# A change to a kernel

A Trainium2 kernel in Tile for eight cores. Each change is traced through the code before it is run; then its result is given, and at the end why.

## The inputs

From the reference program:

~~~python
kernel_name = 'mk_flamingo_gated_d1_seqx_r4_c52141'
~~~

The reference program's inputs, by name, type and shape, before any split over the cores:

~~~text
x: bfloat16 [8, 256, 512]
ctx_512: bfloat16 [8, 256, 128]
g_xattn: bfloat16 [1]
g_ffn: bfloat16 [1]
L0_ffn_gate_w: bfloat16 [1408, 512]
L0_ffn_up_w: bfloat16 [1408, 512]
L0_ffn_down_w: bfloat16 [512, 1408]
L0_ffn_gate_s: bfloat16 [1408]
L0_ffn_up_s: bfloat16 [1408]
L0_ffn_down_s: bfloat16 [512]
~~~

## The kernel

This version passes the check below.

~~~python
import concourse.bass as bass
from concourse import mybir
from concourse.libnrt import (
    PhysicalAddress,
    get_dma_mask_from_physical,
    logical_to_physical_core_id,
)
F32 = mybir.dt.float32
BF16 = mybir.dt.bfloat16
ALU = mybir.AluOpType
AF = mybir.ActivationFunctionType
ENG = mybir.EngineType
BRANCH = (ENG.PE, ENG.Activation, ENG.DVE, ENG.Pool, ENG.SP)
N_CORES = 8
GROUPS = [list(range(N_CORES))]
EPS = 1e-5
NT = 11
K_NORM2 = 170.0
def input_shard_spec():
    cores = ("core_a", "core_b", "hbm")
    return {
        "x": (cores, None, None),
        "ctx_512": (cores, None, None),
    }
def kernel(tc, ins, outs):
    nc = tc.nc
    x, ctx = ins["x"], ins["ctx_512"]
    gw, uw, dw = ins["L0_ffn_gate_w"], ins["L0_ffn_up_w"], ins["L0_ffn_down_w"]
    gs, us, ds = ins["L0_ffn_gate_s"], ins["L0_ffn_up_s"], ins["L0_ffn_down_s"]
    out = outs[0]
    with (
        tc.tile_pool(name="one", bufs=1) as one,
        tc.tile_pool(name="work", bufs=2) as work,
        tc.tile_pool(name="small", bufs=4) as small,
        tc.tile_pool(name="pp", bufs=3) as pp,
        tc.tile_pool(name="psc", bufs=2, space=bass.MemoryType.PSUM) as psc,
        tc.tile_pool(name="pgu", bufs=2, space=bass.MemoryType.PSUM) as pgu,
        tc.tile_pool(name="pm", bufs=2, space=bass.MemoryType.PSUM) as pm,
    ):
        x_sb = one.tile([128, 2, 512], BF16, name="x_sb")
        ctx_sb = one.tile([128, 2, 8, 16], BF16, name="ctx_sb")
        s_rows = one.tile([2 * NT, 128], BF16, name="s_rows")
        s_col = one.tile([128, 2 * NT], F32, name="s_col")
        ds_row = one.tile([128, 512], BF16, name="ds_row")
        ds_tg = one.tile([128, 512], BF16, name="ds_tg")
        g_t = one.tile([128, 4, NT * 128], BF16, name="g_t")
        u_t = one.tile([128, 4, NT * 128], BF16, name="u_t")
        d_t = one.tile([128, NT, 512], BF16, name="d_t")
        d_s = one.tile([128, NT, 512], BF16, name="d_s")
        g_in = one.tile([128, 2], BF16, name="g_in")
        tg_x = one.tile([128, 1], F32, name="tg_x")
        sq = one.tile([128, 16, 16], F32, name="sq")
        norm2 = one.tile([128, 16], F32, name="norm2")
        too_long = one.tile([128, 16], BF16, name="too_long")
        flag = one.tile([1, 1], mybir.dt.int32, name="flag")
        tg = one.tile([128, 2], F32, name="tg")
        ones = one.tile([128, 128], BF16, name="ones")
        ident = one.tile([128, 128], BF16, name="ident")
        eps = one.tile([128, 1], F32, name="eps")
        neg_half = one.tile([128, 1], F32, name="neg_half")
        v_aug = one.tile([128, 2, 8, 17], BF16, name="v_aug")
        knat = one.tile([128, 2, 4 * 272], BF16, name="knat")
        km = one.tile([128, 4, 2, 2, 128], BF16, name="km")
        recv = [
            one.tile([128, 8, n], BF16, name=f"recv{i}") for i, n in enumerate((512, 256, 256))
        ]
        class LayerNorm:
            def __init__(self, name, chunks):
                self.name, self.chunks = name, chunks
                self.st = small.tile([128, chunks, 6], F32, name=f"st_{name}", tag="st")
            def stats(self, i, src):
                nc.vector.bn_stats(self.st[:, i], src)
            def aggregate(self):
                self.mv = small.tile([128, 2], F32, name=f"mv_{self.name}", tag="mv")
                self.rs = small.tile([128, 1], F32, name=f"rs_{self.name}", tag="rs")
                nc.vector.bn_aggr(self.mv[:], self.st[:])
            def rstd(self):
                ve = small.tile([128, 1], F32, name=f"ve_{self.name}", tag="ve")
                nc.vector.tensor_scalar(ve[:], self.mv[:, 1:2], EPS, None, ALU.add)
                nc.gpsimd.tensor_tensor(self.rs[:], ve[:], neg_half[:], ALU.pow)
            def rstd_act(self):
                ln = small.tile([128, 1], F32, name=f"ln_{self.name}", tag="ve")
                nc.scalar.activation(ln[:], self.mv[:, 1:2], AF.Ln, bias=eps[:])
                nc.scalar.activation(self.rs[:], ln[:], AF.Exp, scale=-0.5)
            def apply(self, dst, src):
                nc.vector.tensor_scalar(
                    dst, src, self.mv[:, 0:1], self.rs[:, 0:1], ALU.subtract, ALU.mult
                )
        kps, qt = {}, {}
        def bank(shape, dtype, name):
            whole = pm.tile([128, 512 if dtype == F32 else 1024], dtype, name=name, tag="m")
            n = 1
            for d in shape[1:]:
                n *= d
            flat = whole[0 : shape[0], 0:n]
            if len(shape) == 2:
                return flat
            dims = "abcd"[: len(shape) - 1]
            sizes = {d: e for d, e in zip(dims[1:], shape[2:])}
            return flat.rearrange(f"p ({' '.join(dims)}) -> p {' '.join(dims)}", **sizes)
        def keys_transposed(half):
            kps[half] = bank([128, 2, 2, 2, 128], BF16, f"kps{half}")
            for j in range(2):
                for h in range(2):
                    for t in range(2):
                        lo = 128 * (2 * (2 * half + j) + h)
                        nc.tensor.transpose(
                            kps[half][:, j, h, t], knat[:, t, lo : lo + 128], ident[:]
                        )
        sc_of, p_of, pv_of, x1_of, ln_of = {}, {}, {}, {}, {}
        def unit(i):
            return i // 8, (i % 8) // 2, i % 2
        def first_scores():
            sc_of[0] = psc.tile([128, 2, 2, 2, 128], F32, name="sc0", tag="sc")
            for n in range(2):
                for h in range(2):
                    nc.tensor.matmul(
                        sc_of[0][:, n, h], lhsT=km[:, 0, h, 0],
                        rhs=qt[0][:, 2 * n : 2 * n + 2], start=True, stop=True,
                    )
        def first_exponent():
            p_of[0] = pp.tile([128, 2, 4, 128], BF16, name="p0", tag="p")
            for n in range(2):
                nc.scalar.activation(
                    p_of[0][:, :, 2 * n : 2 * n + 2], sc_of[0][:, n], AF.Exp, scale=0.25
                )
        def scores(i):
            s, j, t = unit(i)
            sc_of[i] = psc.tile([128, 2, 4, 128], F32, name=f"sc{i}", tag="sc")
            for h in range(2):
                rows = slice(64 * h, 64 * (h + 1)) if i >= 11 else slice(0, 128)
                nc.tensor.matmul(
                    sc_of[i][:, h], lhsT=km[rows, j, h, t], rhs=qt[s][rows], start=True, stop=True
                )
        def exponent(i):
            p_of[i] = pp.tile([128, 2, 4, 128], BF16, name=f"p{i}", tag="p")
            nc.scalar.activation(p_of[i][:], sc_of[i][:], AF.Exp, scale=0.25)
        def values(i):
            s, j, t = unit(i)
            if t == 0:
                pv_of[s, j] = bank([128, 8, 17], F32, f"pv{s}{j}")
            for h in range(2):
                for g in range(4):
                    nc.tensor.matmul(
                        pv_of[s, j][:, 4 * h + g], lhsT=p_of[i][:, h, g],
                        rhs=v_aug[:, t, j + 4 * h], start=t == 0 and h == 0 and g == 0,
                        stop=t == 1, skip_group_check=True,
                    )
        def pair(t, j):
            return t.rearrange("p (h j e) -> p h j e", h=2, j=4)[:, :, j]
        def finalize(s, j):
            pv = pv_of[s, j]
            if j == 0:
                x1_of[s] = one.tile([128, 512], BF16, name=f"x1_{s}")
                ln_of[s] = LayerNorm(f"f{s}", 4)
            rec = small.tile([128, 8, 1], F32, name=f"rec{s}{j}", tag="rec")
            nc.vector.reciprocal(rec[:], pv[:, :, 16:17])
            at = work.tile([128, 8, 16], BF16, name=f"at{s}{j}", tag="at")
            nc.vector.tensor_tensor(
                at[:], pv[:, :, 0:16], rec[:].to_broadcast([128, 8, 16]), ALU.mult
            )
            nc.vector.scalar_tensor_tensor(
                pair(x1_of[s][:], j), at[:].rearrange("p (h g) d -> p h (g d)", h=2), tg_x[:],
                pair(x_sb[:, s], j), ALU.mult, ALU.add,
            )
            pair_stats(s, j)
        def pair_stats(s, j):
            ln_of[s].stats(j, pair(x1_of[s][:], j))
        def subtract_max():
            pv = bank([128, 2, 17], F32, "pvx")
            with tc.For_i(0, 4, name="pairs") as j:
                for s, h, g0 in [(s, h, g0) for s in range(2) for h in range(2) for g0 in (0, 2)]:
                    sn = pgu.tile([128, 2, 256], F32, name=f"sn{s}{h}{g0}", tag="gu")
                    for n in range(2):
                        nc.tensor.matmul(
                            sn[:, n], lhsT=qt[s][:, g0 + n],
                            rhs=km[:, bass.ds(j, 1), h].rearrange("p c t k -> p (c t k)"),
                            start=True, stop=True,
                        )
                    top = small.tile([128, 2], F32, name=f"top{s}{h}{g0}", tag="top")
                    nc.vector.tensor_reduce(
                        out=top[:], in_=sn[:], axis=mybir.AxisListType.X, op=ALU.max
                    )
                    bias = small.tile([128, 2], F32, name=f"bias{s}{h}{g0}", tag="bias")
                    nc.vector.tensor_scalar(bias[:], top[:], -0.25, None, ALU.mult)
                    pn = work.tile([128, 2, 256], BF16, name=f"pn{s}{h}{g0}", tag="pn")
                    for n in range(2):
                        nc.scalar.activation(
                            pn[:, n], sn[:, n], AF.Exp, bias=bias[:, n : n + 1], scale=0.25
                        )
                    pt_ps = pgu.tile([128, 2, 2, 128], BF16, name=f"pt_ps{s}{h}{g0}", tag="gu")
                    for n in range(2):
                        for t in range(2):
                            nc.tensor.transpose(
                                pt_ps[:, n, t], pn[:, n, 128 * t : 128 * (t + 1)], ident[:]
                            )
                    pt = work.tile([128, 2, 2, 128], BF16, name=f"pt{s}{h}{g0}", tag="pt")
                    nc.vector.tensor_copy(pt[:], pt_ps[:])
                    for n in range(2):
                        for t in range(2):
                            nc.tensor.matmul(
                                pv[:, n], lhsT=pt[:, n, t],
                                rhs=v_aug[:, t, bass.ds(j + 4 * h, 1)].rearrange("p c e -> p (c e)"),
                                start=t == 0, stop=t == 1,
                            )
                    rec = small.tile([128, 2, 1], F32, name=f"recx{s}{h}{g0}", tag="recx")
                    nc.vector.reciprocal(rec[:], pv[:, :, 16:17])
                    at = work.tile([128, 2, 16], F32, name=f"atx{s}{h}{g0}", tag="atx")
                    nc.vector.tensor_tensor(
                        at[:], pv[:, :, 0:16], rec[:].to_broadcast([128, 2, 16]), ALU.mult
                    )
                    cols = x_sb[:, s, bass.ds(64 * j + (256 * h + 16 * g0), 32)]
                    nc.vector.scalar_tensor_tensor(
                        cols, at[:].rearrange("p h d -> p (h d)"), tg[:, 0:1], cols,
                        ALU.mult, ALU.add,
                    )
            zeros = [(sc_of[i][:].rearrange("p h g q -> p (h g q)"), 1024) for i in (8, 9)]
            zeros.append((qt[1][:].rearrange("p g q -> p (g q)"), 512))
            for dst, n in zeros:
                nc.scalar.activation(
                    dst, x_sb[:].rearrange("p s e -> p (s e)")[:, 0:n], AF.Copy, scale=0.0
                )
            nc.vector.memset(tg_x[:], 0.0)
            for j in range(4):
                nc.vector.tensor_copy(pair(x1_of[0][:], j), pair(x_sb[:, 0], j))
                pair_stats(0, j)
        zq = {}
        def queries_apply(s):
            zq[s] = work.tile([128, 4, 8, 16], BF16, name=f"zq{s}", tag="zq")
            src = x_sb[:, s].rearrange("p (c g d) -> p c g d", c=8, g=4)
            dst = zq[s][:].rearrange("p g c d -> p c g d")
            for g in (slice(0, 2), slice(2, 4)) if s == 0 else (slice(0, 4),):
                lns[s].apply(dst[:, :, g], src[:, :, g])
        def queries_transpose(s):
            qt[s] = one.tile([128, 4, 128], BF16, name=f"qt{s}")
            n = 2 if s == 0 else 4
            for g0 in range(0, 4, n):
                ps = pgu.tile([128, n, 128], BF16, name=f"qps{s}{g0}", tag="gu")
                for g in range(n):
                    nc.tensor.transpose(
                        ps[:, g], zq[s][:, g0 + g].rearrange("p c d -> p (c d)"), ident[:]
                    )
                nc.vector.tensor_copy(qt[s][:, g0 : g0 + n], ps[:])
        with tc.manual_schedule():
            nc.sync.dma_start(out=x_sb[:, 0], in_=x[0, 0:128, :])
            nc.scalar.dma_start(
                out=ctx_sb[:], in_=ctx[0].rearrange("(t p) (k d) -> p t k d", p=128, d=16)
            )
            nc.vector.memset(ones[:], 1.0)
            nc.vector.memset(eps[:], EPS)
            nc.vector.memset(neg_half[:], -0.5)
            nc.sync.dma_start(out=x_sb[:, 1], in_=x[0, 128:256, :])
            nc.scalar.preload_act_table_set("natural_log_exp_and_others")
            warm = small.tile([128, 1], F32, name="warm", tag="warm")
            nc.scalar.activation(warm[:], eps[:], AF.Ln)
            for i in range(3):
                lo, hi = 512 * i, min(512 * (i + 1), NT * 128)
                k0, k1 = 4 * i, min(4 * (i + 1), NT)
                nc.sync.dma_start_transpose(
                    out=d_t[:, k0:k1], in_=dw[:, 128 * k0 : 128 * k1]
                )
                for src, dst in ((gw, g_t), (uw, u_t)):
                    nc.sync.dma_start_transpose(out=dst[:, :, lo:hi], in_=src[lo:hi, :])
            nc.gpsimd.affine_select(
                out=ident[:], in_=ones[:], pattern=[[-1, 128]], compare_op=ALU.is_equal,
                fill=0.0, base=0, channel_multiplier=1,
            )
            for i, name in enumerate(("g_xattn", "g_ffn")):
                nc.gpsimd.dma_start(
                    out=g_in[:, i : i + 1],
                    in_=ins[name][:].unsqueeze(0).to_broadcast([128, 1]),
                )
            nc.gpsimd.dma_start(out=ds_row[:], in_=ds[:].unsqueeze(0).to_broadcast([128, 512]))
            for w, src in enumerate((gs, us)):
                nc.gpsimd.dma_start(
                    out=s_rows[NT * w : NT * (w + 1), :],
                    in_=src.rearrange("(k p) -> k p", p=128),
                )
            nc.vector.memset(knat[:], 0.0)
            nc.vector.memset(v_aug[:, :, :, 16:17], 1.0)
            heat = psc.tile([128, 4, 128], F32, name="heat", tag="sc")
            for i in range(7):
                nc.tensor.matmul(
                    heat[:], lhsT=ones[:], rhs=ones[:].unsqueeze(1).to_broadcast([128, 4, 128]),
                    start=True, stop=True,
                )
            lns = [LayerNorm(f"q{s}", 1) for s in range(2)]
            lns[0].stats(0, x_sb[:, 0])
            for h in range(2):
                nc.vector.tensor_copy(
                    knat[:].rearrange("p t (j e) -> p t j e", e=272)[:, :, :, 192 * h : 192 * h + 16],
                    ctx_sb[:, :, 4 * h : 4 * h + 4],
                )
            lns[0].aggregate()
            lns[0].rstd_act()
            nc.gpsimd.tensor_copy(v_aug[:, :, :, 0:16], ctx_sb[:])
            nc.gpsimd.tensor_tensor(
                sq[:], ctx_sb[:].rearrange("p t k d -> p (t k) d"),
                ctx_sb[:].rearrange("p t k d -> p (t k) d"), ALU.mult,
            )
            keys_transposed(0)
            nc.scalar.copy(km[:, 0], kps[0][:, 0])
            queries_apply(0)
            queries_transpose(0)
            nc.vector.tensor_copy(km[:, 1], kps[0][:, 1])
            first_scores()
            first_exponent()
            scores(1)
            keys_transposed(1)
            e2g = small.tile([128, 2], F32, name="e2g", tag="e2g")
            nc.scalar.activation(e2g[:], g_in[:], AF.Exp, scale=2.0)
            lns[1].stats(0, x_sb[:, 1])
            lns[1].aggregate()
            lns[1].rstd()
            nc.vector.tensor_copy(km[:, 2:4], kps[1])
            nc.vector.tensor_scalar(e2g[:], e2g[:], 1.0, None, ALU.add)
            nc.vector.reciprocal(e2g[:], e2g[:])
            nc.vector.tensor_scalar(tg[:], e2g[:], -2.0, 1.0, ALU.mult, ALU.add)
            nc.gpsimd.tensor_copy(tg_x[:], tg[:, 0:1])
            queries_apply(1)
            nc.vector.tensor_reduce(
                out=norm2[:], in_=sq[:], axis=mybir.AxisListType.X, op=ALU.add
            )
            nc.vector.tensor_scalar(too_long[:], norm2[:], K_NORM2, None, ALU.is_gt)
            nc.gpsimd.tensor_scalar(ds_tg[:], ds_row[:], tg[:, 1:2], None, ALU.mult)
            def scale_down(k0, k1):
                for k in range(k0, k1):
                    nc.gpsimd.tensor_tensor(d_s[:, k], d_t[:, k], ds_tg[:], ALU.mult)
            scale_down(0, 5)
            for i in range(8):
                if i:
                    exponent(i)
                if i < 7:
                    scores(i + 2)
                values(i)
                if i == 7:
                    scores(9)
                if i == 1:
                    queries_transpose(1)
                if i % 2:
                    finalize(*unit(i)[:2])
                if i == 2:
                    fl_ps = pgu.tile([1, 16], F32, name="fl_ps", tag="gu")
                    nc.tensor.matmul(
                        fl_ps[:], lhsT=ones[:, 0:1], rhs=too_long[:], start=True, stop=True
                    )
                    nc.vector.tensor_reduce(
                        out=flag[:], in_=fl_ps[:], axis=mybir.AxisListType.X, op=ALU.max
                    )
                if i == 3:
                    s_ps = pgu.tile([128, 2 * NT], BF16, name="s_ps", tag="gu")
                    nc.tensor.transpose(s_ps[:], s_rows[:], ident[0 : 2 * NT, 0 : 2 * NT])
                    nc.vector.tensor_copy(s_col[:], s_ps[:])
                if i == 5:
                    unsafe = nc.values_load(flag[:], engines=BRANCH, min_val=0, max_val=128)
            def gate_up(w, k, b):
                return (g_t, u_t)[w][:, b, 128 * k : 128 * (k + 1)]
            groups = [(s, k, min(k + 2, NT)) for s in range(2) for k in range(0, NT, 2)]
            gu_of, zt_of, zf_of = {}, {}, {}
            hdn = [one.tile([128, NT, 128], BF16, name=f"hdn{s}") for s in range(2)]
            pieces = []
            halves = [slice(256 * n, 256 * (n + 1)) for n in range(2)]
            def normalize(s):
                if s not in zf_of:
                    zf_of[s] = work.tile([128, 512], BF16, name=f"zf{s}", tag="z")
                for cols in halves:
                    ln_of[s].apply(zf_of[s][:, cols], x1_of[s][:, cols])
            def transpose_z(s):
                zt_of[s] = one.tile([128, 4, 128], BF16, name=f"zt{s}")
                if s == 0:
                    ps = [
                        pgu.tile([128, 2, 128], BF16, name=f"zps{n}", tag="gu")[:]
                        for n in range(2)
                    ]
                else:
                    whole = pgu.tile([128, 4, 128], BF16, name="zps", tag="gu")
                    ps = [whole[:, 0:2], whole[:, 2:4]]
                for b in range(4):
                    nc.tensor.transpose(
                        ps[b // 2][:, b % 2], zf_of[s][:, 128 * b : 128 * (b + 1)], ident[:]
                    )
                for n in range(2) if s == 0 else ():
                    nc.vector.tensor_copy(zt_of[s][:, 2 * n : 2 * n + 2], ps[n])
                if s:
                    nc.vector.tensor_copy(zt_of[s][:], whole[:])
            def multiply(n, only=None):
                s, k0, k1 = groups[n]
                if only in (None, 0):
                    pool, tag = (pgu, "gu") if n in (0, 1, 6, 10, 11) else (psc, "sc")
                    if n in (4, 5, 9):
                        pool, tag = pm, "m"
                    gu_of[n] = pool.tile([128, 2, 2, 128], F32, name=f"gu{n}", tag=tag)
                for k in range(k0, k1) if only is None else (k0 + only,):
                    for w in range(2):
                        for b in range(4):
                            nc.tensor.matmul(
                                gu_of[n][:, w, k - k0], lhsT=gate_up(w, k, b),
                                rhs=zt_of[s][:, b], start=b == 0, stop=b == 3,
                            )
            si_of = {}
            def gate(n):
                s, k0, k1 = groups[n]
                si_of[n] = small.tile([128, 2, 128], F32, name=f"si{n}", tag="si")
                for k in range(k0, k1):
                    nc.scalar.activation(
                        si_of[n][:, k - k0], gu_of[n][:, 0, k - k0], AF.Silu,
                        scale=s_col[:, k : k + 1],
                    )
            def hidden(n):
                s, k0, k1 = groups[n]
                for k in range(k0, k1):
                    nc.vector.scalar_tensor_tensor(
                        hdn[s][:, k], si_of[n][:, k - k0], s_col[:, NT + k : NT + k + 1],
                        gu_of[n][:, 1, k - k0], ALU.mult, ALU.mult,
                    )
            def project(s, lo, hi):
                yo = bank([128, hi - lo], F32, f"yo{s}{lo}")
                for k in range(NT):
                    nc.tensor.matmul(
                        yo, lhsT=hdn[s][:, k], rhs=d_s[:, k, lo:hi],
                        start=k == 0, stop=k == NT - 1,
                    )
                o = one.tile([128, hi - lo], BF16, name=f"o{s}{lo}")
                nc.vector.tensor_tensor(o[:], yo, x1_of[s][:, lo:hi], ALU.add)
                pieces.append((s, lo, hi, o))
            with tc.If(unsafe > 0, name="long_keys"):
                subtract_max()
            ln_of[0].aggregate()
            ln_of[0].rstd()
            scale_down(5, 10)
            normalize(0)
            for i in range(8, 16):
                exponent(i)
                if i + 2 < 16:
                    scores(i + 2)
                values(i)
                if i == 10:
                    transpose_z(0)
                    finalize(1, 0)
                if i >= 11:
                    multiply((i - 11) // 2, (i - 11) % 2)
                    if i % 2:
                        finalize(*unit(i)[:2])
            ln_of[1].aggregate()
            ln_of[1].rstd()
            scale_down(10, NT)
            gate(0)
            gate(1)
            hidden(0)
            multiply(2, 1)
            multiply(3)
            normalize(1)
            gate(2)
            hidden(1)
            multiply(4)
            transpose_z(1)
            gate(3)
            hidden(2)
            multiply(5)
            gate(4)
            hidden(3)
            gate(5)
            hidden(4)
            hidden(5)
            multiply(6)
            multiply(7)
            project(0, 0, 512)
            for n in range(6, 12):
                if 7 < n + 1 < 12:
                    multiply(n + 1)
                gate(n)
                hidden(n)
            project(1, 0, 256)
            project(1, 256, 512)
            with tc.collective(
                replica_groups=GROUPS, shared_outs=[r[:] for r in recv], sems=6
            ) as cc:
                for arm in tc.SwitchCoreId([ENG.Pool, ENG.SP, ENG.Activation], n=256):
                    r = arm.logical % N_CORES
                    base = arm.logical - r
                    par = arm.node_id_4
                    me = arm.pa.phys
                    def phys(q):
                        return logical_to_physical_core_id(base + q, par, trn_type="TRN2")
                    ph0 = phys(0)
                    pa0 = PhysicalAddress.from_phys(ph0, node_id=par)
                    groups = ((1, 4), (4, 8))
                    if r == 0:
                        cc.wait_entry_barrier(synchronizes=[t[:] for t in recv])
                    for i, (s, lo, hi, o) in enumerate(pieces):
                        if r:
                            cc.remote_dma(
                                recv[i][:, r], o[:], remote_sem=cc.sems[2 * i + (r >= 4)],
                                pid=pa0.pnc, routing_id=pa0.rid,
                                dma_engine_mask=get_dma_mask_from_physical(me, ph0),
                            )
                            continue
                        dst = out[:, 128 * s : 128 * (s + 1), lo:hi].rearrange("r p e -> p r e")
                        nc.sync.dma_start(out=dst[:, 0], in_=o[:])
                        for j, (r0, r1) in enumerate(groups):
                            total = sum(
                                get_dma_mask_from_physical(phys(q), ph0).bit_count()
                                for q in range(r0, r1)
                            )
                            cc.wait_inc(cc.sems[2 * i + j], total, acquire=[recv[i][:, r0:r1]])
                            queue = nc.scalar if i and j else nc.sync
                            queue.dma_start(out=dst[:, r0:r1], in_=recv[i][:, r0:r1])
~~~

## The check

Each version is built for the chip and then run in the instruction-level simulator with its race detector on. The run must end, and the outputs must be finite and agree with the reference within bounds. A version can fail by a data race, a semaphore race, a deadlock, NaN or inf, wrong values, a read of memory that it has not written, or a refusal by the build. The simulator fills memory that was never written with NaN and refuses most reads of bytes that still belong to an earlier tile. Tile gives a tile its slot at its first write; tiles of one tag take their slots in the order in which the code first writes them, while other ready work may be reordered; a deadlock over slots is found when the kernel is built.

## Change 1, to the kernel above

~~~diff
--- before.py
+++ after.py
@@ -110,20 +110,18 @@
         sc_of, p_of, pv_of, x1_of, ln_of = {}, {}, {}, {}, {}
         def unit(i):
             return i // 8, (i % 8) // 2, i % 2
-        def first_scores():
+        def first_unit():
             sc_of[0] = psc.tile([128, 2, 2, 2, 128], F32, name="sc0", tag="sc")
-            for n in range(2):
-                for h in range(2):
-                    nc.tensor.matmul(
-                        sc_of[0][:, n, h], lhsT=km[:, 0, h, 0],
-                        rhs=qt[0][:, 2 * n : 2 * n + 2], start=True, stop=True,
-                    )
-        def first_exponent():
             p_of[0] = pp.tile([128, 2, 4, 128], BF16, name="p0", tag="p")
             for n in range(2):
-                nc.scalar.activation(
-                    p_of[0][:, :, 2 * n : 2 * n + 2], sc_of[0][:, n], AF.Exp, scale=0.25
-                )
+                g = slice(2 * n, 2 * n + 2)
+                for h in range(2):
+                    rows = slice(64 * h, 64 * (h + 1))
+                    nc.tensor.matmul(
+                        sc_of[0][:, n, h], lhsT=km[rows, 0, h, 0], rhs=qt[0][rows, g],
+                        start=True, stop=True,
+                    )
+                nc.scalar.activation(p_of[0][:, :, g], sc_of[0][:, n], AF.Exp, scale=0.25)
         def scores(i):
             s, j, t = unit(i)
             sc_of[i] = psc.tile([128, 2, 4, 128], F32, name=f"sc{i}", tag="sc")
@@ -303,8 +301,7 @@
             queries_apply(0)
             queries_transpose(0)
             nc.vector.tensor_copy(km[:, 1], kps[0][:, 1])
-            first_scores()
-            first_exponent()
+            first_unit()
             scores(1)
             keys_transposed(1)
             e2g = small.tile([128, 2], F32, name="e2g", tag="e2g")
~~~

### Trace

1. Hunk 1 replaces `first_scores` and `first_exponent` with `first_unit`.
   - The PSUM tile `sc0` (tag `sc`) and the SBUF tile `p0` (tag `p`) keep their shapes.
   - The four score matmuls read `km[rows, 0, h, 0]` and `qt[0][rows, g]` on 64 partitions instead of 128.
   - The exponent for `n` now sits inside the `n` loop.

   Hunk 2 replaces the two calls with `first_unit()`, before `scores(1)`. No semaphore is written by hand.

2. Are the partitions that the contraction no longer reads really zero? `knat` is cleared by `nc.vector.memset(knat[:], 0.0)`. Keys are copied to columns `272*j + 192*h` up to plus 16, from context head `4*h + j`. The transpose takes `lo = 256*j + 128*h`.
   - For j=0, h=0 the keys lie at columns 0..15, and the block is 0..127, so they fall on rows 0..15.
   - For j=0, h=1 the keys lie at 192..207, and the block is 128..255, so they fall on rows 64..79.
   - A middle trip is j=1, h=0: keys at 272..287, block from 256, rows 16..31.
   - The last is j=3, h=1: keys at 1008..1023, block from 896, rows 112..127.

   Every h=0 block is nonzero only below row 64, and every h=1 block only from row 64 up. The dropped products were zeros.

3. Do the rows of `qt[0]` match? `zq` is laid out `[p, g, c, d]`, and each transpose puts `c*16 + d` on partitions. Head c = 4*h + j therefore sits at `64*h + 16*j`. For h=1, j=0 that is row 64, which agrees with step 2. `qt[0][rows, g]` is `[64, 2, 128]`, so 256 moving columns, and the stationary operand is `[64, 128]`. Both start at partition 0 or 64, and the output is 128 partitions by 256 columns. The operands are legal and the arithmetic is unchanged.

4. Who writes the operands before the first read?
   - `nc.scalar.copy(km[:, 0], kps[0][:, 0])` writes `km[:, 0]` on all rows.
   - `queries_transpose(0)` writes `qt[0]` in two copies of two groups each.

   Both are issued before `first_unit()`, and the dependencies between engines are generated from these accesses. No unwritten byte is read.

5. Which PSUM banks do the matmuls write? `sc0` is `[128, 2, 2, 2, 128]` F32. One partition holds 2*2*2*128 = 1024 words, or 4096 bytes: two banks of 2 KiB. The stride of `n` is 2*2*128 = 512 words, exactly one bank. The stride of `h` is 256 words, half a bank. Running the loop:
   - n=0, h=0: rows 0..63, bank 0 of the tile, words 0..255.
   - n=0, h=1: rows 64..127, bank 0, words 256..511.
   - n=1, h=0: rows 0..63, bank 1, words 0..255.
   - n=1, h=1: rows 64..127, bank 1, words 256..511.

   All outputs cover partitions 0..127, so all four quadrants are shared within each pair.

6. Is anything placed between the two matmuls of one bank? Before the change both spanned the whole array (128 contraction rows), so they were one row tile and followed each other. Now h=0 uses the upper half of the array and h=1 the lower half. These are different row tiles, which may run at the same time. Both instructions are on TensorE, write disjoint words, and have no data dependency. The exponent for `n` is issued after both and waits for both, so it does not separate them. The LDWEIGHTS of h=1 goes to another row group and can be pulled ahead of the h=0 matmul, which does nothing to keep the two apart.

7. Does queue order protect the pair? The Trainium skill's page "PSUM — Partial Sum Buffer" says different row tiles cannot access one bank at the same time, and that software must synchronise them. It reports a collision error for such writes at four or more fp32 columns per matmul. Here each matmul writes 256 columns. In-order start and completion do not make the two disjoint in time, since the page "TensorE: Matmul & The Clock Gate" describes packed row tiles starting about 4 ns apart. Tile adds only queue order between two TensorE instructions. The collision stands for n=0 and again for n=1.

8. Does `scores(i)` for i >= 11 contradict this, since it also halves the rows? Its tile is `[128, 2, 4, 128]`, and it writes `sc_of[i][:, h]`. The stride of `h` there is 4*128 = 512 words, one full bank. Row tile 0 writes the first bank and row tile 64 the second, so no bank is shared by two row tiles. The first unit differs precisely in putting both `h` values in one bank.

9. Is there an accumulation fault as well? Each matmul has `start=True, stop=True`. The second clears the written-bits of the bank, but nothing later adds onto the first half, so the stored words would stay intact apart from the collision.

10. Does moving the exponent create another hazard? For n=0 ScalarE reads bank 0 while TensorE goes on to bank 1. These are different banks, and bank 0 gets no further write from this unit.

11. Does slot order change? `heat` takes the first `sc` slot, `sc0` the second, and `sc1` reuses the slot of `heat`, as before. `p0` is still the first `p` tile. No cycle over slots arises, and no space is added.

12. The forecast is a PSUM bank conflict, met at the first `n` trip between the h=0 and h=1 matmuls, on the main path and not under the conditional. It follows from the fixed addresses and row tiles, with nothing ordering them. The values, operands, slots and unwritten-memory checks close. What remains uncertain is only whether the detector reports this pair of same-engine writes.

Verdict before the run: it fails with a data race (chance of passing: 5 in 100).

### Result

The version failed with a data race.

~~~text
concourse.bass_interp.WorkerRaceCondition: Worker process crashed during simulation: 1 (exit code 1), 2 (exit code 1), 3 (exit code 1), 4 (exit code 1), 5 (exit code 1), 6 (exit code 1), 7 (exit code 1), 8 (exit code 1)
Worker 1 raised bass_rust.PsumBankConflict: PSUM bank conflict (core 0): PE WRITE(sc0_214) and the earlier PE WRITE(sc0_214) both use PSUM bank 2, partitions 0-31, and nothing orders them: the earlier instruction is PE instruction #40 and engine PE is only synchronized with PE instructions through #34. PSUM collision: two Tensor Engine matmuls from different row tiles (stationary operands at SBUF partitions 0 and 64, tiling mode 64x128) write the same PSUM bank quadrant (partitions 0-127 and 0-127) without ordering. The PE array runs different row tiles of one tiling mode concurrently; on trn2 [cut]
Prior Instruction I-216 :  PE Matmult wait:S[DVE_88]>=12 out=[dt.float32@sc0_214_set:[[1024, 128], [1, 256]]] in=[dt.bfloat16@qt0_204_set:[[512, 64], [1, 256]], dt.bfloat16@km_138_set:[[2048, 64], [1, 128]]] start_tensor_calc=True stop_tensor_calc=True tile_size=(64, 128) tile_position=(0, 0) ldweights=False  layer=timed_kernel
Current Instruction I-217 :  PE Matmult out=[dt.float32@sc0_214_set+256:[[1024, 128], [1, 256]]] in=[dt.bfloat16@qt0_204_set+32768:[[512, 64], [1, 256]], dt.bfloat16@km_138_set+131328:[[2048, 64], [1, 128]]] start_tensor_calc=True stop_tensor_calc=True tile_size=(64, 128) tile_position=(64, 0) ldweights=False  update:S[PE_88]+=2 layer=timed_kernel
Prior Instruction Traceback:
File "kernel.py", line 304, in kernel
first_unit()
File "kernel.py", line 120, in first_unit
nc.tensor.matmul(
~~~

## Trying a fix

Steps 5 to 7 found this fault: I-216 (stationary rows from 0) and I-217 (rows from 64, output at `sc0_214_set+256`) both write PSUM bank 2. Queue order between them is insufficient; each row tile needs its own bank, so `h` must select the bank, as in `scores`.

~~~diff
--- before.py
+++ after.py
@@ -119,8 +119,8 @@
                     rows = slice(64 * h, 64 * (h + 1))
                     nc.tensor.matmul(
-                        sc_of[0][:, n, h], lhsT=km[rows, 0, h, 0], rhs=qt[0][rows, g],
+                        sc_of[0][:, h, n], lhsT=km[rows, 0, h, 0], rhs=qt[0][rows, g],
                         start=True, stop=True,
                     )
-                nc.scalar.activation(p_of[0][:, :, g], sc_of[0][:, n], AF.Exp, scale=0.25)
+                nc.scalar.activation(p_of[0][:, :, g], sc_of[0][:, :, n], AF.Exp, scale=0.25)
         def scores(i):
             s, j, t = unit(i)
~~~

The stride of `h` becomes 512 words, so row tile 0 writes only the first bank and row tile 64 only the second. The exponent still reads `[128, 2, 2, 128]`, in the order of its output. The new risk is that the first exponent reads both banks before the matmuls of `n` = 1 write them; Tile orders that same-bank pair across engines, without a cycle. Slots and space are unchanged, so a pass is likely. Chance of passing: 93 in 100.

The patched version passed the check.

The strides show that the two row tiles share no bank, and the run reports no conflict and good values; the patched version was not run on a chip. The patch cures the fault and keeps both parts of the change. It gives up an overlap: the n=1 matmuls wait for the n=0 exponent, which now reads both banks. "`h` must select the bank" is too strong, since real ordering within each pair would also do. `scores` needs no mending.

## Why change 1 failed

The rule stands in the message and in the Trainium skill's PSUM page: different row tiles may not write one bank × quadrant at once, and software must order them. Before the change both matmuls contracted over all 128 rows, so they were one row tile, for which queue order was enough.

The chip would be affected too: the PSUM page measured error 1004 for such writes at four or more fp32 columns. This kernel was not run on a chip.

The trace in hindsight. The forecast was right, and steps 5 to 7 decided it. Step 8 rightly shows why `scores(i)` for i >= 11 is safe, and the patched version gives the first unit the same `h` step of one bank. The message settles the doubt left in step 12, "whether the detector reports this pair of same-engine writes": it does, at the n=0 pair. The n=1 pair has the same arithmetic, but no run reports it. Step 10 holds for the version it traces; in the patched version the n=0 exponent reads both banks, so the n=1 matmuls have to wait for it.

To carry over. When a matmul's contraction is cut to part of the partitions, so that neighbouring matmuls start at different operand partitions, check by the output's strides and partitions that those row tiles write different PSUM banks or different quadrants, or are ordered. Queue order on TensorE does not protect a bank × quadrant shared by different row tiles of one tiling mode.
